# A change to a kernel

A Trainium2 kernel in raw Bass. Each change is traced through the code before it is run; then its result is given, and at the end why.

## The inputs

From the reference program:

~~~python
kernel_name = 'mk_recurrent_d1_jaxref_r4_da2846'
_drawn_inputs = setup_inputs
def setup_inputs(seed: int=0):
    np.random.seed(seed)
    _w = jnp.asarray
    def _L0_attn_setup():
        import jax, jax.numpy as jnp
        import numpy as np
        D_IN = 512
        D_OUT = 512
        NUM_HEADS = 16
        HEAD_DIM = D_OUT // NUM_HEADS
        BLOCK_SIZE = 512
        BATCH = 4
        key = jax.random.key(seed)
        k_x, k_q, k_k, k_v, k_o = jax.random.split(key, 5)
        scale = 1.0 / np.sqrt(D_IN)
        return {'x': jax.random.normal(k_x, (BATCH, BLOCK_SIZE, D_IN), dtype=jnp.float32), 'Wq': jax.random.normal(k_q, (D_OUT, D_IN), dtype=jnp.float32) * scale, 'Wk': jax.random.normal(k_k, (D_OUT, D_IN), dtype=jnp.float32) * scale, 'Wv': jax.random.normal(k_v, (D_OUT, D_IN), dtype=jnp.float32) * scale, 'Wo': jax.random.normal(k_o, (D_OUT, D_OUT), dtype=jnp.float32) * scale}
    _L0_attn_in = _L0_attn_setup()
    def _L0_ffn_setup():
        import jax, jax.numpy as jnp
        import numpy as np
        B, S, D, H = (4, 512, 512, 2048)
        def fwht(x):
            orig_shape = x.shape
            n = orig_shape[-1]
            x = x.reshape(-1, n)
            h = 1
            while h < n:
                xb = x.reshape(-1, n // (2 * h), 2, h)
                a = xb[:, :, 0, :]
                b = xb[:, :, 1, :]
                x = jnp.stack([a + b, a - b], axis=2).reshape(-1, n)
                h *= 2
            scale = jnp.asarray(1.0 / np.sqrt(n), dtype=x.dtype)
            return (x * scale).reshape(orig_shape)
        key = jax.random.key(seed)
        kx, k1, k2, k3 = jax.random.split(key, 4)
        x = jax.random.normal(kx, (B, S, D), dtype=jnp.float32)
        W1 = jax.random.normal(k1, (H, D), dtype=jnp.float32) * (1.0 / np.sqrt(D))
        W2 = jax.random.normal(k2, (D, H), dtype=jnp.float32) * (1.0 / np.sqrt(H))
        W3 = jax.random.normal(k3, (H, D), dtype=jnp.float32) * (1.0 / np.sqrt(D))
        return {'x': x, 'W1': W1, 'W2': W2, 'W3': W3}
    _L0_ffn_in = _L0_ffn_setup()
    _d = {'L0_attn_x': _L0_attn_in['x'], 'L0_attn_Wq': _L0_attn_in['Wq'], 'L0_attn_Wk': _L0_attn_in['Wk'], 'L0_attn_Wv': _L0_attn_in['Wv'], 'L0_attn_Wo': _L0_attn_in['Wo'], 'L0_ffn_W1': _L0_ffn_in['W1'], 'L0_ffn_W2': _L0_ffn_in['W2'], 'L0_ffn_W3': _L0_ffn_in['W3']}
    _x0 = _d['L0_attn_x']
    _d['L0_attn_x'] = jax.random.normal(jax.random.fold_in(jax.random.key(seed), 1), (2, 1024, 512), dtype=_x0.dtype)
    del _x0
    return _d
def setup_inputs(seed=0):
    import zlib
    import numpy as np
    out = dict(_drawn_inputs(seed))
    spreads = {}
    factors = {}
    for name, (base, spread) in spreads.items():
        noise = np.random.default_rng([zlib.crc32(name.encode()), seed]).standard_normal(out[name].shape)
        drawn = base * np.exp(spread * noise) if base else spread * noise
        out[name] = jnp.asarray(drawn.astype(out[name].dtype))
    for name, factor in factors.items():
        out[name] = (out[name] * factor).astype(out[name].dtype)
    return out
~~~

## The kernel

This version passes the check below. Parts that the changes do not touch are left out, as marked.

~~~python
import concourse.bass as bass
from concourse import mybir
from contextlib import ExitStack
import itertools
F32 = mybir.dt.float32
F32R = mybir.dt.float32r
F16 = mybir.dt.float16
BF16 = mybir.dt.bfloat16
ALU = mybir.AluOpType
ACT = mybir.ActivationFunctionType
AX = mybir.AxisListType
P = 128
B, S, D = 2, 1024, 512
HID = 2048
NH, DH = 16, 32
KT = D // P
JT = HID // P
NT = S // P
W = 512
NC = S // W
TPC = W // P
# ... lines 22 to 36 left out
VN = 2 * DH + 1
STACK = 3 * DH
# ... lines 39 to 41 left out
NS = len(STEPS)
MAX_ORDER = [7, 0, 5, 1, 6, 2, 4, 3]
NE = 4
SLOTS = NH * NS
DRAIN = 6
CT_AT = 0
# ... lines 48 to 67 left out
GROUPS = 4
LAST_SLAB_AT = 4
LAST_PAIR_AT = 3
GMM = 3 * KT
# ... lines 72 to 81 left out
BUSY_FIRST, BUSY_LAST = 33, 6
STATS_AT = [(0, 1), (1, 1)]
# ... lines 84 to 89 stand in the diff
    even, last = SLOTS - NS, SLOTS + 2
    if g < even:
        return FFN_PRE + (g + 1) // NS * GROUPS * GMM + sum(FFN_SHARE[:(g + 1) % NS])
    done = FFN_PRE + even * GROUPS * GMM // NS
# ... lines 94 to 96 left out
def build(nc, x, wq, wk, wv, wo, w1w3, w2, hadamard, out):
# ... lines 98 to 103 left out
    with ctx:
        def sb(name, shape, dt, stack=ctx):
            return stack.enter_context(nc.sbuf_tensor(name, shape, dt))
        def bank(name, banks=1):
            return ctx.enter_context(nc.psum_tensor(name, [P, banks, W], F32))
        def sem(name):
            return ctx.enter_context(nc.semaphore(name))
# ... lines 111 to 113 left out
        v_unscale = sb("v_unscale", [P, KT], F32)
# ... lines 115 to 119 left out
        ctx_nat = sb("ctx_nat", [P, NT, D], F32)
        w13 = sb("w13", [P, 2, D], F32)
# ... lines 122 to 125 left out
        var, std, rstd, tmp = (sb(n, [P, NT], F32) for n in ("var", "std", "rstd", "tmp"))
        w13_scale, w13_half, w13_unscale = (sb(n, [P, JT], F32) for n in ("w13_scale", "w13_half", "w13_unscale"))
# ... lines 128 to 133 stand in the diff
            hidden = sb("hidden", [P, JT, S], F32, r)
        with ExitStack() as r:
            w16_hi = [sb(f"w16_{m}_hi", [P, 2 * KT, D], F16, r)[:, 0:KT, :] for m in range(2)]
            w16_lo = [sb(f"w16_{m}_lo", [P, 2 * KT, D], F16, r)[:, 0:KT, :] for m in range(2)]
# ... lines 138 to 140 left out
        wv_hi = sb("wv_hi", [P, KT, D], F16)
        wv_lo = sb("wv_lo", [P, KT, D], F16)
        wht_in = [sb(f"wht_in{i}", [P, JT, P], F32) for i in range(2)]
        with ExitStack() as r:
            xb = sb("xb", [P, NT, D], F32, r)
        with ExitStack() as r:
# ... lines 147 to 152 stand in the diff
            widths = [min(W, (c + 1) * W - k * P) for c, k in STEPS]
            with ExitStack() as q:
                xt_hi = sb("xt_hi", [P, KT, S], F32R, q)
                xt_lo = sb("xt_lo", [P, KT, S], F32R, q)
            p_hi = [sb(f"p_hi{s}", [P, widths[s]], F16, r) for s in range(NS)]
            p_lo = [sb(f"p_lo{s}", [P, widths[s]], F16, r) for s in range(NS)]
# ... lines 159 to 190 left out
            o_sb = [sb(f"o_sb{i}", [P, TPC, VN], F32, r) for i in range(NC)]
            rden = [sb(f"rden{i}", [P, TPC], F32, r) for i in range(NC)]
            with ExitStack() as q:
                qk_st16.insert(0, sb("qk16_st0", [P, 2, 2 * S], F16, q))
            qk_st.insert(0, sb("qk_st0", [P, 2, S], F32R, r))
        q_st = [[t[:, 0, 0:S] for t in stacks] for stacks in (qk_st, qk_st16)]
# ... lines 197 to 204 stand in the diff
        g_lo.append(sb("g_lo1", [P, JT // 2, D], F16))
        sb("room_after_g_lo1", [P, JT // 2 * D - 2 * P], F16)
        h_hi = [sb(f"h_hi{i}", [P, JT // 2, P], F16) for i in range(2)]
        w2_hi = [sb(f"w2_hi{i}", [P, D], F32R)[:] for i in range(2)]
        w2_lo = [sb(f"w2_lo{i}", [P, D], F32R)[:] for i in range(2)]
        h_lo = [sb(f"h_lo{i}", [P, JT // 2, P], F16) for i in range(2)]
        x_in = [sb(f"x_in{i}", [P, D], F32) for i in range(2)]
        y = [sb(f"y{i}", [P, D], F32) for i in range(2)]
        F = [bank("f0"), bank("f1")]
        SB = [bank("s0"), bank("s1")]
        M = bank("m", 2)
        X = bank("xs")
        O = bank("o")
# ... lines 218 to 232 left out
        wo_in, wo_hi_done, wo_lo_done = sem("wo_in"), sem("wo_hi_done"), sem("wo_lo_done")
# ... lines 234 to 236 left out
        ones_ready, ssq_ready = sem("ones_ready"), sem("ssq_ready")
        stack_in = [sem(f"stack_in{i}") for i in range(3)]
        max_ps, max_done, mt_ps, m_hi_done, m_lo_done, m_in = (
            sem(n) for n in ("max_ps", "max_done", "mt_ps", "m_hi_done", "m_lo_done", "m_in"))
        scores_ps, exp_done, mask_done, p_hi_done, p_lo_done, pv_done = (
            sem(n) for n in ("scores_ps", "exp_done", "mask_done", "p_hi_done", "p_lo_done", "pv_done"))
        max_begun, mask_begun = sem("max_begun"), sem("mask_begun")
# ... lines 244 to 249 stand in the diff
        w13_stored, w13_back = sem("w13_stored"), [sem(f"w13_back{i}") for i in range(2)]
        ffn_ps, tanh_done, gate_done, hidden_done = (
            sem(n) for n in ("ffn_ps", "tanh_done", "gate_done", "hidden_done"))
        ct_ps, ct_hi_done, ct_lo_done, attn_ps, attn_done = (
            sem(n) for n in ("ct_ps", "ct_hi_done", "ct_lo_done", "attn_ps", "attn_done"))
# ... lines 255 to 280 left out
        def after(e, s, count):
            if count > 0:
                e.wait_ge(s, count)
# ... lines 284 to 323 left out
        def max_parts(t):
            half = (t + 1) * P // 2
# ... lines 326 to 374 left out
        def _(sp):
# ... lines 376 to 478 left out
            def heads(b):
                n0 = b * NH
# ... lines 481 to 504 left out
                for half in range(2):
# ... lines 506 to 519 stand in the diff
                if b == 0:
                    for a in range(0, JT, 2):
# ... lines 522 to 525 left out
                        half, at = divmod(a, JT // 2)
                        for part, src in ((0, g_hi), (1, g_lo)):
                            sp.dma_start(g_dram[part, :, a:a + 2, :], src[half][:, at:at + 2, :]
                                         ).then_inc(g_stored, 16)
                else:
                    sp.wait_ge(g_stored, JT * 16)
                    sp.wait_ge(pv_done, B * NH * NS)
                    for half in range(2):
# ... lines 534 to 539 stand in the diff
                    sp.wait_ge(y_done[i], tp + (b * NT // 2 + 1))
                    sp.dma_start(out[b, bass.ds((tp * 2 + i) * P, P), :], y[i][:]).then_inc(y_stored[i], 16)
                def turn_x16(t):
                    sp.wait_ge(xn_lo_done, t + 1)
                    for dst, src in ((x16_hi, xn_hi), (x16_lo, xn_lo)):
                        sp.dma_start_transpose(dst[:, :, t * P:(t + 1) * P], src[:, t % TPC, :]
                                               ).then_inc(x16_in[t // TPC], 16)
                sp.wait_ge(ctx_done, (b + 1) * NH * NC)
                load_x(0, 0)
# ... lines 549 to 554 stand in the diff
                    for i in range(2):
                        store_y(tp, i)
                        load_x(tp * 2 + (i + 2), i)
                        if b + 1 < B:
                            for t in TURN_AT.get((tp, i), ()):
# ... lines 560 to 584 left out
        def _(pool):
# ... lines 586 to 596 left out
            def slab_step(s, st, half, part):
                if s == D // P - 1:
                    src, dst = (wht_in[1], wht_in[0]) if st % 2 == 0 else (wht_in[0], wht_in[1])
                elif s == 2 and st >= 2:
                    src, dst = (wht_in[0], wht_in[1]) if st % 2 == 0 else (wht_in[1], wht_in[0])
                else:
                    src, dst = (wht_in[s % 2], wht_mid) if st % 2 == 0 else (wht_mid, wht_in[s % 2])
# ... lines 604 to 680 left out
            for b in range(B):
# ... lines 682 to 684 left out
                if b == 0:
                    pool.memset(ones_r[:].bitcast(F32), 1.0).then_inc(ones_ready, 1)
# ... lines 687 to 692 stand in the diff
                if b == 0:
                    for piece in range(4):
# ... lines 695 to 699 left out
        def _(act):
            def split_weight(b, i):
                act.wait_ge(weight_in[i % 5], weights_loaded(b, i))
                m, kt = divmod(i, KT)
                if b == 0:
                    act.activation(w_hi[m][:, kt, :], raw[i % 5], ACT.Copy).then_inc(split_hi, 1)
# ... lines 706 to 708 left out
            def split_wv(b, kt):
                act.wait_ge(wv_scaled, b * KT + kt + 1)
                act.activation(wv_hi[:, kt, :], wv_raw[:, kt, :], ACT.Copy, scale=WV_TOP).then_inc(wv_hi_done, 1)
# ... lines 712 to 715 left out
            def root(b, half):
                c = slice(half * TPC, (half + 1) * TPC)
                act.wait_ge(var_done, 2 * b + half + 1)
                act.activation(std[:, c], var[:, c], ACT.Sqrt).then_inc(sqrt_done, 1)
            def xt(b, t):
# ... lines 721 to 727 stand in the diff
                act.activation(xn_hi[:, t % TPC, :], xb[:, t, :], ACT.Copy, scale=X_TOP).then_inc(xn_hi_done, 1)
            def x16(b, t):
                act.wait_ge(xt_lo_done, t + 1)
                act.activation(x16_hi[:, :, t * P:(t + 1) * P], xt_bank(t).rearrange("p (k c) -> p k c", k=KT),
                               ACT.Copy, scale=X_TOP).then_inc(x16_hi_done, 1)
# ... lines 733 to 838 left out
            def w13_squares(n):
# ... lines 840 to 844 left out
                act.activation(scan_tile(n) if n else w13_hi[0][:], scan_tile(n), ACT.Square,
                               accum_out=w13_ssq[:, n:n + 1]).then_inc(w13_sum, 1)
            def w2_squares(slab, piece):
# ... lines 848 to 858 left out
                if slab < 2:
                    act.activation(SB[1][:, 0, :], v[:, piece * W:(piece + 1) * W], ACT.Square,
                                   accum_out=w2_ssq[:, column:column + 1]).then_inc(w2_sum, 1)
                else:
                    act.activation(squares[:], v[:, piece * 2 * D:(piece + 1) * 2 * D], ACT.Square,
                                   scale=1.0 if slab == 2 else 4.0,
                                   accum_out=w2_ssq[:, column:column + 1]).then_inc(w2_sum, 1)
# ... lines 866 to 883 left out
            def heads(b):
                n0 = b * NH
# ... lines 886 to 889 left out
                for g in range(SLOTS + DRAIN):
# ... lines 891 to 906 left out
                    for m in range(2):
                        if b == 0 and s == SCALE_AT[m] and j + 1 < NH:
                            scale_w13(n0 + j + 1, m)
                        if b == 0 and s == HIGH_AT[m] and j + 1 < NH:
# ... lines 911 to 918 stand in the diff
                    act.wait_ge(attn_ps, b * NT + t - 1)
                act.activation(ct_hi[t % 2][:], ct_bank(t).rearrange("p (k c) -> p k c", k=KT),
                               ACT.Copy).then_inc(ct_hi_done, 1)
            def tail(b):
                def hidden_hi(t, halves=(0, 1)):
                    for i in halves:
                        act.wait_ge(h_used[i], 1 + t + b * NT)
                        act.activation(h_hi[i][:], hidden[:, i * (JT // 2):(i + 1) * (JT // 2), bass.ds(t * P, P)],
                                       ACT.Copy).then_inc(h_hi_done[i], 1)
                def w2_high(a):
                    act.wait_ge(w2_in[a % 5], (a // 5 + 1) * 16)
                    if a >= 2:
                        act.wait_ge(had_ps, a - 1)
# ... lines 932 to 938 stand in the diff
                        act.activation(g_hi[a // (JT // 2)][:, a % (JT // 2), :], had_bank(a), ACT.Copy,
                                       scale=g_scale[:, a:a + 1]).then_inc(g_hi_done, 1)
                        if a + 2 < JT:
                            w2_high(a + 2)
# ... lines 943 to 952 stand in the diff
                        w2_high(1)
                    if t == NT - 2:
# ... lines 955 to 960 stand in the diff
                    act.wait_ge(y_stored[i], 1 + (tp + b * NT // 2) * 16)
                    act.activation(y[i][:], F[i][:, 0, :], ACT.Tanh, scale=g_back[:, 0:1]).then_inc(silu_t, 1)
# ... lines 963 to 965 left out
                for tp in range(NT // 2 - 1):
                    for i in range(2):
                        hidden_hi(tp * 2 + (i + 1))
                        gate(tp, i)
                        if b + 1 < B and (tp, i) in NORM_AT:
                            root(b + 1, NORM_AT.index((tp, i)))
                        if b + 1 < B:
                            for t in TURN_AT.get((tp, i), ()):
# ... lines 974 to 976 left out
                if b + 1 < B:
# ... lines 978 to 997 left out
        def _(dve):
# ... lines 999 to 1036 left out
            def normalise(b, half):
# ... lines 1038 to 1045 left out
                dve.reciprocal(tmp[:, c], std[:, c]).then_inc(newton, 1)
                dve.wait_ge(newton, 4 * n + 1)
                dve.scalar_tensor_tensor(tmp[:, c], tmp[:, c], 0.5, var[:, c], ALU.mult, ALU.mult).then_inc(newton, 1)
                dve.wait_ge(newton, 4 * n + 2)
                dve.scalar_tensor_tensor(tmp[:, c], std[:, c], 0.5, tmp[:, c], ALU.mult, ALU.add).then_inc(newton, 1)
                dve.wait_ge(newton, 4 * n + 3)
                dve.reciprocal(rstd[:, c], tmp[:, c]).then_inc(newton, 1)
                dve.wait_ge(newton, 4 * n + 4)
                for t in tiles:
                    dve.tensor_scalar(xb[:, t, :], xb[:, t, :], mv[:, t, 0:1], rstd[:, t:t + 1],
                                      ALU.subtract, ALU.mult).then_inc(xn_done, 1)
            def xt(b, t):
                dve.wait_ge(xt_hi_done, b * NT + t + 1)
# ... lines 1059 to 1064 stand in the diff
                                         ALU.mult, ALU.subtract).then_inc(xn_lo_done, 1)
            def x16(b, t):
                dve.wait_ge(x16_hi_done, x16_no(b, t))
                at = (slice(None), slice(None), slice(t * P, (t + 1) * P))
                dve.scalar_tensor_tensor(x16_lo[at], xt_bank(t).rearrange("p (k c) -> p k c", k=KT), X_TOP,
                                         x16_hi[at], ALU.mult, ALU.subtract).then_inc(x16_lo_done, 1)
            def scale_of_w13(n):
                at = (slice(None), tiles_of(n))
                power, scale = (v[at].bitcast(mybir.dt.int32) for v in (w13_pow, w13_scale))
                dve.wait_ge(w13_sum_ps, n + 1)
                dve.tensor_scalar(power, w13_sum_bank(n).bitcast(mybir.dt.int32), 1, 0x7F800000,
                                  ALU.logical_shift_right, ALU.bitwise_and).then_inc(w13_scale_step, 1)
# ... lines 1077 to 1086 left out
            def scale_of_g():
                power, scale = (v[:].bitcast(mybir.dt.int32) for v in (w2_power, w2_scale))
# ... lines 1089 to 1110 left out
            def scale_of_qk():
                power, scale = (v[:].bitcast(mybir.dt.int32) for v in (qk_power, qk_scale))
# ... lines 1113 to 1204 left out
            def maxima_lo(n):
                dve.wait_ge(m_hi_done, n + 1)
                if n < NH:
                    dve.scalar_tensor_tensor(m_lo[:], X[0:NT, 0, 0:P], -1.0, m_hi[:].bitcast(F32), ALU.mult,
                                             ALU.subtract).then_inc(m_lo_done, 1)
                else:
                    dve.scalar_tensor_tensor(m16_lo[:], X[0:NT, 0, 0:P], -1.0 / M_TOP, m16_hi[:], ALU.mult,
                                             ALU.subtract).then_inc(m_lo_done, 1)
            def probs_lo(q):
# ... lines 1214 to 1216 left out
                dve.tensor_tensor(p_lo[s][:], expd[q % NE][:, 0:end - need], p_hi[s][:], ALU.subtract
                                  ).then_inc(p_lo_done, 1)
            def split_wo(b, kt):
# ... lines 1220 to 1230 stand in the diff
                dve.reciprocal(rden[c][:], o_sb[c][:, :, 2 * DH]).then_inc(rden_done, 1)
            def gate(n, c):
                dve.wait_ge(tanh_done, n * NC + c + 1)
                dve.scalar_tensor_tensor(hidden_part(n, c), hidden_part(n, c), 1.0, F[0][:], ALU.add, ALU.mult
                                         ).then_inc(gate_done, 1)
            def hide(n, c):
                dve.wait_ge(gate_done, n * NC + c + 1)
                dve.wait_ge(ffn_ps, n * GROUPS + 2 * c + 2)
                dve.scalar_tensor_tensor(hidden_part(n, c), hidden_part(n, c), H_BACK, F[1][:], ALU.mult, ALU.mult
                                         ).then_inc(hidden_done, 1)
            def heads(b):
                n0 = b * NH
                for g in range(SLOTS + DRAIN):
# ... lines 1244 to 1260 left out
                    if g - 1 in MT_PLAN:
                        maxima_lo(n0 + MT_PLAN[g - 1])
                        if b == 0 and MT_PLAN[g - 1] - 1 in SUM_PLAN:
                            scale_of_w13(SUM_PLAN[MT_PLAN[g - 1] - 1])
# ... lines 1265 to 1272 stand in the diff
                                  ct_hi[t % 2][:].bitcast(F32), ALU.subtract).then_inc(ct_lo_done, 1)
            def tail(b):
                def hidden_lo(t, halves=(0, 1)):
                    for i in halves:
                        dve.wait_ge(h_hi_done[i], t + (b * NT + 1))
                        dve.tensor_tensor(h_lo[i][:],
                                          hidden[:, i * (JT // 2):(i + 1) * (JT // 2), bass.ds(t * P, P)],
                                          h_hi[i][:], ALU.subtract).then_inc(h_lo_done[i], 1)
# ... lines 1281 to 1286 left out
                def g_low(pair):
                    for a in (2 * pair, 2 * pair + 1):
                        dve.wait_ge(g_hi_done, a + 1)
                        dve.scalar_tensor_tensor(g_lo[a // (JT // 2)][:, a % (JT // 2), :], had_bank(a),
                                                 g_scale[:, a:a + 1], g_hi[a // (JT // 2)][:, a % (JT // 2), :],
                                                 ALU.mult, ALU.subtract
                                                 ).then_inc(g_lo_done, 1)
                        if a + 2 < JT:
                            w2_low(a + 2)
# ... lines 1296 to 1303 stand in the diff
                        w2_low(1)
# ... lines 1305 to 1308 left out
                def finish(tp, i):
# ... lines 1310 to 1313 left out
                    dve.wait_ge(silu_a[i], 1 + tp + (b * NT // 2 + 1))
                    dve.tensor_tensor(y[i][:].unsqueeze(1), y[i][:].unsqueeze(1), ctx_nat[:, bass.ds(t, 1), :],
                                      ALU.mult).then_inc(silu_s, 1)
                    dve.wait_ge(silu_s, t + (b * NT + 1))
                    dve.wait_ge(x_again[i], (tp + (b * NT // 2 + 1)) * 16)
# ... lines 1319 to 1323 left out
                dve.wait_ge(attn_done, (b + 1) * NT)
                for tp in range(NT // 2 - 1):
                    for i in range(2):
                        hidden_lo(tp * 2 + (i + 1))
                        finish(tp, i)
                        if b + 1 < B and (tp, i) in STATS_AT:
                            statistics(b + 1, STATS_AT.index((tp, i)))
# ... lines 1331 to 1336 stand in the diff
                finish(NT // 2 - 1, 0)
                if b + 1 < B:
# ... lines 1339 to 1344 left out
                else:
                    dve.wait_ge(x_again[1], B * (NT // 2) * 16)
# ... lines 1347 to 1364 left out
        def _(pe):
            begin_at_one(pe, *h_used)
            def three(o, a_hi, a_lo, b_hi, b_lo, first, last):
                pe.matmul(o, a_hi, b_hi, start=first, stop=False)
                pe.matmul(o, a_hi, b_lo, start=False, stop=False)
                return pe.matmul(o, a_lo, b_hi, start=False, stop=last)
            def transpose_xn(b, t):
# ... lines 1372 to 1374 left out
                for kt in range(KT):
                    mm = pe.transpose(xt_bank(t)[:, kt * P:(kt + 1) * P], xb[:, t, kt * P:(kt + 1) * P],
# ... lines 1377 to 1381 left out
            def project(b):
                def first_groups():
                    def products(g, p, kts=range(KT)):
# ... lines 1385 to 1389 left out
                        for kt in kts:
# ... lines 1391 to 1394 left out
                            mm = pe.matmul(group_bank(g), w[:, kt, r * P:(r + 1) * P], v[:, kt, 0:W],
                                           start=p == 0 and kt == 0, stop=p == 2 and kt == KT - 1)
                        return mm
                    if b > 0:
                        pe.wait_ge(silu_a[0], 1 + b * (NT // 2))
                    if b == 0:
# ... lines 1401 to 1406 stand in the diff
                    if b == 0:
                        pe.wait_ge(xt_lo_done, TPC)
# ... lines 1409 to 1412 left out
                def group(g):
# ... lines 1414 to 1430 left out
                    for kt in range(KT):
# ... lines 1432 to 1438 left out
                        mm = three(o, *a, *v, kt == 0, kt == KT - 1)
# ... lines 1440 to 1478 left out
            def transpose_v_scale():
                pe.wait_ge(v_scale_step, 2)
                pe.wait_ge(x16_lo_done, x16_no(0, 7))
                for kt in range(KT):
                    mm = pe.transpose(M[:, 1, kt * P:(kt + 1) * P], v_scale[:, kt * P:(kt + 1) * P], ident[:])
# ... lines 1484 to 1495 left out
            def maxima(n, r):
# ... lines 1497 to 1511 left out
                for at, end in parts:
                    mm = pe.matmul(bank[:, at:end], q[0:STACK, t * P:(t + 1) * P], k[0:STACK, at:end],
                                   start=True, stop=True)
                if masked_by_matmul(n, t):
                    mm = pe.matmul(bank[:, t * P:(t + 1) * P], ident_b[:], causal[:, S - P:S], start=False, stop=True,
# ... lines 1517 to 1531 left out
            def context(q):
# ... lines 1533 to 1541 left out
                for t in range(need // P, end // P):
# ... lines 1543 to 1546 left out
                    mm = pe.matmul(O[:, 0, first + DH:first + VN], p_lo[s][:, at:at + P], v[:, DH:VN], start=False,
# ... lines 1548 to 1550 left out
            def ffn(n, first, end):
                for i in range(first, end):
# ... lines 1553 to 1566 left out
                    mm = pe.matmul(F[m][:, 0, :], w, v, start=k == 0, stop=k == GMM - 1)
                    if k == GMM - 1:
                        mm.then_inc(ffn_ps, 1)
            def heads(b):
                n0 = b * NH
# ... lines 1572 to 1579 left out
                for g in range(SLOTS + DRAIN):
# ... lines 1581 to 1590 left out
                    for first, end in CTX_PLAN.get(g, []):
                        for q in range(first, end):
                            context(n0 * NS + q)
                    if g in MT_PLAN:
                        transpose_maxima(n0 + MT_PLAN[g])
                        if b == 0 and MT_PLAN[g] - 1 in SUM_PLAN:
                            sum_of_squares(SUM_PLAN[MT_PLAN[g] - 1])
# ... lines 1598 to 1604 stand in the diff
                        for t in range(2):
                            transpose_ctx(b, t)
            def transpose_ctx(b, t):
# ... lines 1608 to 1611 left out
                if t == TPC:
                    pe.wait_ge(ctx_done, (b + 1) * NH * NC)
                for kt in range(KT):
                    mm = pe.transpose(ct_bank(t)[:, kt * P:(kt + 1) * P],
                                      ctx_nat[:, t, kt * P:(kt + 1) * P], ident[:])
                mm.then_inc(ct_ps, 1)
            def tail(b):
                def hadamard_128(a):
                    if a == 0:
                        pe.wait_ge(had_ready, 1)
                    if a == 1:
                        pe.wait_ge(o_copied, NH * NC)
                    pe.wait_ge(w2_lo_done, a + 1)
                    if a >= 2:
                        pe.wait_ge(g_lo_done, a - 1)
# ... lines 1627 to 1632 stand in the diff
                    if t == 0:
                        pe.wait_ge(ct_hi_done, b * NT + 1)
                    else:
                        pe.wait_ge(ct_lo_done, b * NT + t + 1)
                    if t >= 2:
                        pe.wait_ge(attn_done, b * NT + t - 1)
                    for kt in range(KT):
                        for w in (wo_hi, wo_lo):
                            pe.matmul(M[:, t % 2, :], ct_hi[t % 2][:, kt, :], w[:, kt, :],
                                      start=kt == 0 and w is wo_hi, stop=False)
                    if t == 0:
                        pe.wait_ge(ct_lo_done, b * NT + 1)
                    for kt in range(KT):
                        mm = pe.matmul(M[:, t % 2, :], ct_lo[t % 2][:, kt, :], wo_hi[:, kt, :],
# ... lines 1647 to 1652 stand in the diff
                    if b == 0 and t >= 1:
                        hadamard_128(2 * t - 2)
                        hadamard_128(2 * t - 1)
                def down(tp, i):
                    t = tp * 2 + i
                    pe.wait_ge(silu_a[i], 1 + tp + b * NT // 2)
                    for h in range(2):
# ... lines 1660 to 1664 left out
                        for k in range(JT // 2):
                            j = h * (JT // 2) + k
                            mm = three(F[i][:, 0, :], h_hi[h][:, k, :], h_lo[h][:, k, :], g_hi[h][:, k, :],
# ... lines 1668 to 1672 left out
                def last_down():
                    pe.wait_ge(silu_a[1], B * (NT // 2))
                    pe.wait_ge(attn_done, B * NT)
                    for i in range(2):
                        ps, cols = last_half(i)
                        for h in range(2):
                            pe.wait_ge(h_lo_done[h], B * NT)
                            for k in range(JT // 2):
                                j = h * (JT // 2) + k
                                mm = three(ps, h_hi[h][:, k, :], h_lo[h][:, k, :], g_hi[h][:, k, cols],
                                           g_lo[h][:, k, cols], j == 0, j == JT - 1)
                        mm.then_inc(last_ps, 1)
# ... lines 1685 to 1690 stand in the diff
                            last_down()
                        else:
                            down(tp, i)
            pe.wait_ge(const_ready, 6)
            for b in range(B):
# ... lines 1696 to 1726 left out
~~~

## The check

Each version is built for the chip and then run in the instruction-level simulator with its race detector on. The run must end, and the outputs must be finite and agree with the reference within bounds. A version can fail by a data race, a semaphore race, a deadlock, NaN or inf, wrong values, a read of memory that it has not written, or a refusal by the build. The simulator fills memory that was never written with NaN and refuses most reads of bytes that still belong to an earlier tile.

## Change 1, to the kernel above

~~~diff
--- before.py
+++ after.py
@@ -84,6 +84,9 @@
 NORM_AT = [(1, 0), (2, 0)]
 TURN_AT = {(1, 1): (0, 1), (2, 0): (2, 3), (2, 1): (4, 5)}
 TURN_LAST = (6, 7)
+CT_TOP = 32.0
+CT16_AT = {-2: 0, -1: 1, 0: 2, 1: 3}
+WO_SUM_AT, WO_SCALE_AT = (1, 0), (1, 1)
 TURNED = 2 * TPC * 16
 FFN_ALL = NH * GROUPS * GMM
 def ffn_upto(g):
@@ -128,6 +131,8 @@
         g_scale = sb("g_scale", [P, JT], F32)
         w2_power, w2_scale, h_top, h_top_back, g_back = (
             sb(n, [P, 1], F32) for n in ("w2_power", "w2_scale", "h_top", "h_top_back", "g_back"))
+        wo_power, wo_back, wo_scale, wo_ssq = (sb(n, [P, w], F32) for n, w in (
+            ("wo_power", 1), ("wo_back", 1), ("wo_scale", KT), ("wo_ssq", 2)))
         qk_power, qk_scale, qk_back, qk_ssq = (sb(n, [P, w], F32) for n, w in (
             ("qk_power", 2), ("qk_scale", 2), ("qk_back", 1), ("qk_ssq", 4)))
         with ExitStack() as r:
@@ -147,6 +152,11 @@
             qk_st = [sb(f"qk_st{i}", [P, 2, S], F32R, r) for i in (1, 2)]
         with ExitStack() as r:
             qk_st16 = [sb(f"qk16_st{i}", [P, 2, 2 * S], F16, r) for i in (1, 2)]
+        with ExitStack() as r:
+            wo16, ct16 = [], [[], []]
+            for part in ("hi", "lo"):
+                wo16.append(sb(f"wo16_{part}", [P, KT, D], F16, r))
+                ct16[0].append(sb(f"ct16_0_{part}", [P, TPC, KT, P], F16, r))
         wo_hi = sb("wo_hi", [P, KT, D], F32R)
         wo_lo = sb("wo_lo", [P, KT, D], F32R)
         with ExitStack() as r:
@@ -197,8 +207,12 @@
         k_st = [[t[:, 1, 0:S] for t in stacks] for stacks in (qk_st, qk_st16)]
         g_hi = [sb(f"g_hi{i}", [P, JT // 2, D], F16) for i in range(2)]
         g_lo = [sb("g_lo0", [P, JT // 2, D], F16)]
+        with ExitStack() as r:
+            wo_ones = sb("wo_ones", [P, P], F32, r)
         xn_hi = sb("xn_hi", [P, TPC, D], F16)
         xn_lo = sb("xn_lo", [P, TPC, D], F16)
+        with ExitStack() as r:
+            ct16[1] = [sb(f"ct16_1_{part}", [P, TPC, KT, P], F16, r) for part in ("hi", "lo")]
         ct_hi = [sb(f"ct_hi{i}", [P, KT, P], F32R) for i in range(2)]
         ct_lo = [sb(f"ct_lo{i}", [P, KT, P], F32R) for i in range(2)]
         sb("room_for_x16", [P, 2 * KT, S], F16)
@@ -244,6 +258,9 @@
         o_copied, rden_done, sum_done, ctx_done = (
             sem(n) for n in ("o_copied", "rden_done", "sum_done", "ctx_done"))
         x16_hi_done, x16_lo_done = sem("x16_hi_done"), sem("x16_lo_done")
+        cn_hi_done, cn_lo_done, ct_in = sem("cn_hi_done"), sem("cn_lo_done"), [sem(f"ct_in{t}") for t in range(NT)]
+        wo_ones_ready, wo_sum, wo_sum_ps, wo_scale_step = (
+            sem(n) for n in ("wo_ones_ready", "wo_sum", "wo_sum_ps", "wo_scale_step"))
         xn_hi_done, xn_lo_done, x16_in = sem("xn_hi_done"), sem("xn_lo_done"), [sem(f"x16_in{i}") for i in range(NC)]
         w13_scaled, w13_sum, w13_sum_ps, w13_scale_step, scan_in = sem("w13_scaled"), sem("w13_sum"), sem("w13_sum_ps"), sem("w13_scale_step"), [sem(f"scan_in{i}") for i in range(3)]
         w13_in, w13_hi_done, w13_lo_done = sem("w13_in"), sem("w13_hi_done"), sem("w13_lo_done")
@@ -506,14 +523,22 @@
                     after(sp, wo_lo_done, b * KT + 2 * half if half else 0)
                     sp.dma_start(w13[:], wo[half * 2 * P:(half + 1) * 2 * P, :].rearrange("(k p) d -> p k d", p=P)
                                  ).then_inc(wo_in, 16)
-                sp.wait_ge(p_lo_done, (n0 + NH) * NS)
+                if b > 0:
+                    sp.wait_ge(scores_ps, (n0 + NH - 1) * NS)
+                    for t in range(TPC):
+                        turn_ctx(t)
                 if b == 0:
+                    sp.wait_ge(p_lo_done, (n0 + NH) * NS)
                     sp.wait_ge(wht_stored, D // P * 16)
                     for a in range(3):
                         load_w2b(a)
                     sp.wait_ge(wo_lo_done, (b + 1) * KT)
                     for a in range(3, 5):
                         load_w2b(a)
+            def turn_ctx(t):
+                sp.wait_ge(cn_lo_done, t + 1)
+                for dst, src in zip(ct16[t // TPC], (xn_hi, xn_lo)):
+                    sp.dma_start_transpose(dst[:, t % TPC, :, :], src[:, t % TPC, :]).then_inc(ct_in[t], 16)
             def load_w2b(a):
                 sp.dma_start(raw[a % 5], w2b_dram[a]).then_inc(w2_in[a % 5], 16)
             def tail(b):
@@ -534,6 +559,10 @@
                         for part, dst in ((0, g_hi), (1, g_lo)):
                             sp.dma_start(dst[half][:], g_dram[part, :, half * (JT // 2):(half + 1) * (JT // 2), :]
                                          ).then_inc(g_in[half], 16)
+                        if half == 0:
+                            sp.wait_ge(ffn_ps, (B * NH - 1) * GROUPS)
+                            for t in range(TPC, NT):
+                                turn_ctx(t)
                 def load_x(t, i):
                     sp.dma_start(x_in[i][:], x[b, bass.ds(t * P, P), :]).then_inc(x_again[i], 16)
                 def store_y(tp, i):
@@ -549,6 +578,7 @@
                 load_x(1, 1)
                 if b + 1 < B:
                     sp.wait_ge(attn_ps, (b + 1) * NT)
+                    sp.wait_ge(wo_sum, 2)
                     load_first(b + 1)
                     sp.wait_ge(ffn_ps, (b + 1) * NH * GROUPS)
                 for tp in range(NT // 2 - 1):
@@ -687,6 +717,7 @@
                     pool.memset(w13_ssq[:], 0.0).then_inc(ssq_ready, 1)
                     pool.memset(w2_ssq[:], 0.0).then_inc(ssq_ready, 1)
                     pool.memset(qk_ssq[:], 0.0).then_inc(ssq_ready, 1)
+                    pool.memset(wo_ssq[:], 0.0).then_inc(ssq_ready, 1)
                     pool.wait_ge(xn_done, NT)
                     transform_slab(0)
                     transform_slab(1)
@@ -721,7 +752,26 @@
                 act.wait_ge(xt_ps, b * NT + t + 1)
                 act.activation(xt_hi[:, :, t * P:(t + 1) * P], xt_bank(t).rearrange("p (k c) -> p k c", k=KT),
                                ACT.Copy).then_inc(xt_hi_done, 1)
+            def ctx_high(t):
+                act.wait_ge(ctx_done, (B * NH - 1) * NC + 1 if t < TPC else B * NH * NC)
+                if t == 0:
+                    for half in x16_in:
+                        act.wait_ge(half, TURNED)
+                if t == TPC:
+                    for landed in ct_in[0:TPC]:
+                        act.wait_ge(landed, 32)
+                act.activation(xn_hi[:, t % TPC, :], ctx_nat[:, t, :], ACT.Copy, scale=CT_TOP).then_inc(cn_hi_done, 1)
+            def wo_squares():
+                act.wait_ge(ssq_ready, 4)
+                act.wait_ge(wo_lo_done, KT)
+                for k in range(2):
+                    after(act, wo_sum, k)
+                    act.activation(xn_lo[:, 0:2, :].rearrange("p k d -> p (k d)"),
+                                   wo_hi[:, 2 * k:2 * k + 2, :].rearrange("p k d -> p (k d)").bitcast(F32),
+                                   ACT.Square, accum_out=wo_ssq[:, k:k + 1]).then_inc(wo_sum, 1)
             def xn_high(t):
+                if t == 0:
+                    act.wait_ge(wo_sum_ps, 1)
                 act.wait_ge(xn_done, NT + (t + 1))
                 if t >= TPC:
                     act.wait_ge(x16_in[0], TURNED)
@@ -911,8 +961,10 @@
                             w13_high(n0 + j + 1, m)
                     if g - 1 in MT_PLAN:
                         maxima_hi(n0 + MT_PLAN[g - 1])
-                    if 0 <= g - SLOTS - CT_AT - 1 < 2:
+                    if b == 0 and 0 <= g - SLOTS - CT_AT - 1 < 2:
                         ct_high(b, g - SLOTS - CT_AT - 1)
+                    if b > 0 and g - SLOTS in CT16_AT:
+                        ctx_high(CT16_AT[g - SLOTS])
             def ct_high(b, t):
                 act.wait_ge(ct_ps, b * NT + t + 1)
                 if t >= 2:
@@ -932,7 +984,8 @@
                     act.activation(w2_hi[a % 2], raw[a % 5], ACT.Copy).then_inc(w2_hi_done, 1)
                 def attn_copy(t):
                     act.wait_ge(attn_ps, b * NT + t + 1)
-                    act.activation(ctx_nat[:, t, :], M[:, t % 2, :], ACT.Copy).then_inc(attn_done, 1)
+                    act.activation(ctx_nat[:, t, :], M[:, t % 2, :], ACT.Copy, scale=1.0 if b == 0 else wo_back[:, 0:1]
+                                   ).then_inc(attn_done, 1)
                 def g_high(pair):
                     for a in (2 * pair, 2 * pair + 1):
                         act.wait_ge(had_ps, a + 1)
@@ -943,10 +996,14 @@
                 if b == 0:
                     act.wait_ge(pv_done, NH * NS)
                     act.wait_ge(g_scale_step, 9)
+                else:
+                    act.wait_ge(wo_scale_step, 7)
+                    for t in range(TPC, NT):
+                        ctx_high(t)
                 for t in range(NT):
                     if t >= 1:
                         attn_copy(t - 1)
-                    if t + 2 < NT:
+                    if b == 0 and t + 2 < NT:
                         ct_high(b, t + 2)
                     if b == 0 and t == 0:
                         w2_high(0)
@@ -955,6 +1012,8 @@
                         hidden_hi(0, (0,))
                     if b == 0 and t >= 1:
                         g_high(t - 1)
+                    if b == 0 and t == NT - 1:
+                        wo_squares()
                 attn_copy(NT - 1)
                 def gate(tp, i):
                     act.wait_ge(h_used[1], 1 + tp * 2 + (i + 1 + b * NT))
@@ -1059,6 +1118,28 @@
                 at = (slice(None), slice(None), slice(t * P, (t + 1) * P))
                 dve.tensor_tensor(xt_lo[at], xt_bank(t).rearrange("p (k c) -> p k c", k=KT),
                                   xt_hi[at].bitcast(F32), ALU.subtract).then_inc(xt_lo_done, 1)
+            def ctx_low(t):
+                dve.wait_ge(cn_hi_done, t + 1)
+                dve.scalar_tensor_tensor(xn_lo[:, t % TPC, :], ctx_nat[:, t, :], CT_TOP, xn_hi[:, t % TPC, :],
+                                         ALU.mult, ALU.subtract).then_inc(cn_lo_done, 1)
+            def scale_of_wo():
+                back, power = (v[:].bitcast(mybir.dt.int32) for v in (wo_back, wo_power))
+                dve.wait_ge(wo_sum_ps, 1)
+                dve.tensor_reduce(wo_back[:], X[:, 0, 0:2], axis=AX.X, op=ALU.add).then_inc(wo_scale_step, 1)
+                dve.wait_ge(wo_scale_step, 1)
+                dve.tensor_scalar(back, back, 1, 0x7F800000, ALU.logical_shift_right, ALU.bitwise_and
+                                  ).then_inc(wo_scale_step, 1)
+                dve.wait_ge(wo_scale_step, 2)
+                dve.tensor_scalar(power, back, 0x7F800000, 0, ALU.bitwise_xor, ALU.bitwise_or
+                                  ).then_inc(wo_scale_step, 1)
+                dve.wait_ge(wo_scale_step, 3)
+                dve.tensor_scalar(wo_power[:], wo_power[:], 2.0 ** -50, 2.0 ** 76, ALU.mult, ALU.min
+                                  ).then_inc(wo_scale_step, 1)
+                dve.wait_ge(wo_scale_step, 4)
+                dve.reciprocal(wo_back[:], wo_power[:]).then_inc(wo_scale_step, 1)
+                dve.tensor_scalar(wo_scale[:], v_unscale[:], wo_power[:, 0:1], None, ALU.mult).then_inc(wo_scale_step, 1)
+                dve.wait_ge(wo_scale_step, 5)
+                dve.tensor_scalar(wo_back[:], wo_back[:], 1.0 / CT_TOP, None, ALU.mult).then_inc(wo_scale_step, 1)
             def xn_low(t):
                 dve.wait_ge(xn_hi_done, t + 1)
                 dve.scalar_tensor_tensor(xn_lo[:, t % TPC, :], xb[:, t, :], X_TOP, xn_hi[:, t % TPC, :],
@@ -1220,11 +1301,13 @@
                 if kt == 0:
                     dve.wait_ge(scores_ps, (b * NH + NH - 1) * NS)
                 dve.wait_ge(wo_in, (b * 2 + kt // 2 + 1) * 16)
-                dve.tensor_scalar(wo_hi[:, kt, :], w13[:, kt % 2, :], v_unscale[:, kt:kt + 1], None, ALU.mult
-                                  ).then_inc(wo_hi_done, 1)
+                if b == 0:
+                    hi, lo, minus, scale = wo_hi[:, kt, :], wo_lo[:, kt, :], wo_hi[:, kt, :].bitcast(F32), v_unscale
+                else:
+                    hi, lo, minus, scale = wo16[0][:, kt, :], wo16[1][:, kt, :], wo16[0][:, kt, :], wo_scale
+                dve.tensor_scalar(hi, w13[:, kt % 2, :], scale[:, kt:kt + 1], None, ALU.mult).then_inc(wo_hi_done, 1)
                 dve.wait_ge(wo_hi_done, b * KT + kt + 1)
-                dve.scalar_tensor_tensor(wo_lo[:, kt, :], w13[:, kt % 2, :], v_unscale[:, kt:kt + 1],
-                                         wo_hi[:, kt, :].bitcast(F32), ALU.mult, ALU.subtract
+                dve.scalar_tensor_tensor(lo, w13[:, kt % 2, :], scale[:, kt:kt + 1], minus, ALU.mult, ALU.subtract
                                          ).then_inc(wo_lo_done, 1)
             def denominators(n, c):
                 dve.wait_ge(o_copied, n * NC + c + 1)
@@ -1265,8 +1348,10 @@
                         if b == 0 and MT_PLAN[g - 1] - 1 == W2_SUM_AT:
                             scale_of_g()
                             scale_of_qk()
-                    if 0 <= g - SLOTS - CT_AT - 1 < 2:
+                    if b == 0 and 0 <= g - SLOTS - CT_AT - 1 < 2:
                         ct_low(b, g - SLOTS - CT_AT - 1)
+                    if b > 0 and g - SLOTS in CT16_AT:
+                        ctx_low(CT16_AT[g - SLOTS])
             def ct_low(b, t):
                 dve.wait_ge(ct_hi_done, b * NT + t + 1)
                 dve.tensor_tensor(ct_lo[t % 2][:], ct_bank(t).rearrange("p (k c) -> p k c", k=KT),
@@ -1296,8 +1381,12 @@
                 if b == 0:
                     dve.wait_ge(hidden_done, NH * NC)
                     dve.wait_ge(g_scale_step, 9)
+                    dve.memset(wo_ones[:], 1.0).then_inc(wo_ones_ready, 1)
+                else:
+                    for t in range(TPC, NT):
+                        ctx_low(t)
                 for t in range(NT):
-                    if t + 2 < NT:
+                    if b == 0 and t + 2 < NT:
                         ct_low(b, t + 2)
                     if b == 0 and t == 0:
                         w2_low(0)
@@ -1331,6 +1420,8 @@
                         if b + 1 < B and (tp, i) in NORM_AT:
                             normalise(b + 1, NORM_AT.index((tp, i)))
                         if b + 1 < B:
+                            if (tp, i) == WO_SCALE_AT:
+                                scale_of_wo()
                             for t in TURN_AT.get((tp, i), ()):
                                 xn_low(t)
                 hidden_lo(NT - 1)
@@ -1401,6 +1492,7 @@
                         pe.wait_ge(xt_hi_done, TPC)
                     else:
                         pe.wait_ge(x16_in[0], TURNED)
+                        pe.wait_ge(wo_scale_step, 1)
                     for kt in range(KT):
                         for g in range(2):
                             products(g, 0, [kt])
@@ -1598,7 +1690,7 @@
                         if b == 0 and MT_PLAN[g] - 1 == W2_SUM_AT:
                             sum_of_w2()
                     some_ffn(ffn_upto(g) - kept, ffn_upto(g))
-                    if g == SLOTS + CT_AT:
+                    if b == 0 and g == SLOTS + CT_AT:
                         pe.wait_ge(ctx_done, (n0 + NH - 1) * NC + 1)
                         pe.wait_ge(max_done, (n0 + NH) * NT)
                         pe.wait_ge(m_lo_done, n0 + NH)
@@ -1627,6 +1719,18 @@
                     pe.matmul(had_bank(a), had_r[:], w2_hi[a % 2], start=True, stop=False)
                     pe.matmul(had_bank(a), had_r[:], w2_lo[a % 2], start=False, stop=True
                               ).then_inc(had_ps, 1)
+                def attention_out16(t):
+                    if t == 0:
+                        pe.wait_ge(max_done, (b + 1) * NH * NT)
+                        pe.wait_ge(wo_lo_done, (b + 1) * KT)
+                    pe.wait_ge(ct_in[t], 32)
+                    if t >= 2:
+                        pe.wait_ge(attn_done, b * NT + t - 1)
+                    hi, lo = ct16[t // TPC]
+                    for kt in range(KT):
+                        mm = three(M[:, t % 2, :], hi[:, t % TPC, kt, :], lo[:, t % TPC, kt, :], wo16[0][:, kt, :],
+                                   wo16[1][:, kt, :], kt == 0, kt == KT - 1)
+                    mm.then_inc(attn_ps, 1)
                 def attention_out(t):
                     if t == 0:
                         pe.wait_ge(wo_lo_done, (b + 1) * KT)
@@ -1647,6 +1751,9 @@
                                        start=False, stop=kt == KT - 1)
                     mm.then_inc(attn_ps, 1)
                 for t in range(NT):
+                    if b > 0:
+                        attention_out16(t)
+                        continue
                     attention_out(t)
                     if t + 2 < NT:
                         transpose_ctx(b, t + 2)
@@ -1685,6 +1792,10 @@
                 pe.wait_ge(hidden_done, (b + 1) * NH * NC)
                 for tp in range(NT // 2):
                     for i in range(2):
+                        if b == 0 and (tp, i) == WO_SUM_AT:
+                            pe.wait_ge(wo_ones_ready, 1)
+                            pe.wait_ge(wo_sum, 2)
+                            pe.matmul(X[:, 0, 0:2], wo_ones[:], wo_ssq[:], start=True, stop=True).then_inc(wo_sum_ps, 1)
                         if b + 1 < B and tp * 2 + i == NT - 1:
                             pe.wait_ge(attn_done, (b + 1) * NT)
                         if b + 1 == B and tp * 2 + i == NT - 1:
~~~

### Trace

1. Hunks in order.
 - Constants: CT_TOP, CT16_AT, and the slots for the Wo sum and scale.
 - SBUF: wo_power, wo_back, wo_scale, wo_ssq. wo16 and ct16[0] share an address with wo_hi/wo_lo, wo_ones with xn_hi, ct16[1] with ct_hi/ct_lo.
 - Semaphores: cn_hi_done, cn_lo_done, ct_in[8], wo_ones_ready, wo_sum, wo_sum_ps, wo_scale_step.
 - SP: turn_ctx(0..3) at the end of heads for b=1, p_lo_done wait kept only for b=0, turn_ctx(4..7) between the g reloads, and wo_sum before load_first.
 - Pool: a fourth ssq memset.
 - ACT: ctx_high, wo_squares, a wait in xn_high, the attn_copy scale, and the b branches.
 - DVE: ctx_low, scale_of_wo, split_wo for b=1, the wo_ones memset.
 - PE: wo_scale_step before first_groups, attention_out16, the sum matmul in X, ctx transposes only for b=0.

2. Layout of wo16/ct16[0]. Each tile is 4096 bytes per partition; the order is wo16_hi, ct16_0_hi, wo16_lo, ct16_0_lo, in all 16384. wo_hi and wo_lo are 8192 each, also 16384, so nothing protrudes. The same base also carries xb and stacks 1 and 2, each 16384.

3. Do the b=1 writes there hit live data? split_wo at kt=0 waits `scores_ps, (b * NH + NH - 1) * NS`, and SP waits the same count before turn_ctx(0). That is head 14 finished; head 15 is index 15 % 3 = 0, which is stack 0, outside this region. The float32 Wo was last read in b=0. Its attention reads are covered by attn_ps, and wo_squares' read by `sp.wait_ge(wo_sum, 2)` before load_first(1) refills xb. That added wait is exactly what the new reader needs.

4. wo_squares. Input is wo_hi[:, 2k:2k+2], 1024 elements; output xn_lo[:, 0:2, :], 1024 f16. wo_ssq is initialised by Pool and `ssq_ready, 4` covers the fourth memset. k=1 waits wo_sum 1, so the repeated scratch write is ordered. It runs at t=7 of the b=0 tail, after pv_done and the attention counts, so head readers of those bytes have finished. xn_low(0) follows xn_hi_done, which ACT raises later in its queue.

5. wo_ones is 512 bytes under xn_hi. DVE memsets it after hidden_done and after its own final denominators, which waited o_copied. PE waits wo_ones_ready 1 and wo_sum 2. Could xn_high(0) destroy it too early? `act.wait_ge(wo_sum_ps, 1)` for t == 0 closes that.

6. X bank. The matmul writes X[:, 0, 0:2] at (1,0), after down(0,*). Earlier readers are the maxima splits (m_lo_done) and possibly the transpose or Hadamard banks. PE had waited ct_lo_done 8, and down needs the last g_lo and h_lo. The reader is tensor_reduce at (1,1); `pe.wait_ge(wo_scale_step, 1)` precedes first_groups of b=1. No circular wait appears: DVE reaches scale_of_wo after finish(1,1), which needs down(1,1), which stands after the sum on PE; PE's wait stands later still.

7. scale_of_wo counts: reduce 1, shift/and 2, xor 3, mult/min 4, reciprocal 5, wo_scale 6, final wo_back 7. Each dependent read waits 1, 2, 3, 4 or 5. The Trainium skill says of VectorE that DRAIN does not make a same-engine read-after-write safe. split_wo reads wo_scale without naming count 6. However, normalise at (2,0) waits newton increments from later DVE instructions, and the VectorE queue is strict FIFO, so count 6 is behind them. ACT waits 7 before using wo_back.

8. Values. With v_unscale = u the sum of squares is about 512·u². For u = 1 its exponent field is 136, the shift gives 68, the xor 187, hence 2^60, times 2^-50 = 2^10. Wo of deviation 0.044 becomes 45, peak near 250: f16 is comfortable. wo_back = 2^-10/32 undoes both factors. ctx times 32 overflows only beyond 2047; the scaled V is not printed in full, but a scaling meant for f16 splits gives no sign of that size. The hi/lo three-product sum retains roughly float32 accuracy.

9. ctx first half. ctx_high(0) at g = SLOTS-2 waits `(B * NH - 1) * NC + 1` = 63 of ctx_done and both x16_in at 128, so the x transposes have finished reading xn_hi. ctx_low waits cn_hi_done t+1; SP waits cn_lo_done t+1; ct_in[t] gets 2×16 = 32, each tile on its own semaphore. Could ACT wait for its own later work? Head 15 chunk 0 is steps 0 to 3, slots SLOTS-12 to SLOTS-9, seven slots earlier. The CTX plan and the copy slots are left out; the printed distance suggests no cycle.

10. Do xn_hi/xn_lo overlap a buffer that head 15 still uses? By printed sizes, g_hi and g_lo0 occupy 0..24576, xn 24576..32768, ct_hi/ct_lo 32768..40960. p_hi/p_lo total 4608 elements each, 18432 bytes together if placed at the start, below xn. xt is used only for b=0. The buffers of lines 159 to 190 are left out and cannot be placed; nothing printed shows an overlap.

11. Second half. ctx_high(4) waits ct_in[0:4] at 32, so neither xn tile is overwritten under a DMA; ctx_low(4) follows cn_hi_done 5. SP's turn_ctx(4..7) comes after pv_done for everything and ffn_ps 31·4 = 124. PE produces these in heads, before its tail, so no cycle. ct16[1] fills 4·2048 = 8192 bytes in two parts, matching ct_hi/ct_lo and stopping before room_for_x16. What the ffn_ps wait guards is left out.

12. attention_out16. M is free through max_done 256; wo16 is complete through wo_lo_done 8; each t waits ct_in[t] at 32. Banks alternate t % 2 with attn_done 8+t-1 from t=2. attn_copy overwrites ctx_nat[t] only after attn_ps, which follows ct_in and cn_lo_done, hence both readers. ACT issues ctx_high(4..7) before attn_copy(0), and PE's first product does not depend on attn_copy: no cycle.

13. Removed waits. The b=1 p_lo_done wait on SP preceded only the b=0 loads; the g reload has its own pv_done. PE's b=1 m_lo_done and ctx_done protected transposes no longer issued. The transposes all run on SP, so only one transpose stream exists. Fourteen semaphores are added.

14. No printed fault survives. The riskiest access is ctx_high's write to xn_hi while head 15 is running, closed for printed users by ctx_done 63 and x16_in 128; overlap with left-out buffers remains the doubt. The forecast is a pass, with a data race as the main alternative.

Verdict before the run: it passes the check (chance of passing: 66 in 100).

### Result

The version passed the check.

## Why change 1 passed

A near version read memory that it had not written, or went out of bounds:

~~~text
RuntimeError: Attempt to read data for sbuf tensor wo_hi (id: 63) accessed memory that's potentially conflicting with
  - xb (line 109, 
~~~

From that version to this one:

~~~diff
--- before.py
+++ after.py
@@ -579,4 +579,5 @@
                 if b + 1 < B:
                     sp.wait_ge(attn_ps, (b + 1) * NT)
+                    sp.wait_ge(wo_sum, 2)
                     load_first(b + 1)
                     sp.wait_ge(ffn_ps, (b + 1) * NH * GROUPS)
@@ -1012,4 +1013,6 @@
                     if b == 0 and t >= 1:
                         g_high(t - 1)
+                    if b == 0 and t == NT - 1:
+                        wo_squares()
                 attn_copy(NT - 1)
                 def gate(tp, i):
@@ -1024,6 +1027,4 @@
                         hidden_hi(tp * 2 + (i + 1))
                         gate(tp, i)
-                        if b == 0 and tp + i == 0:
-                            wo_squares()
                         if b + 1 < B and (tp, i) in NORM_AT:
                             root(b + 1, NORM_AT.index((tp, i)))
~~~

The easiest place to break is the new late reader of `wo_hi`. `wo_squares` reads it on ACT in the b=0 tail, while `load_first(b + 1)` refills `xb`; both tiles are allocated at the same base, and each 16384-byte span (`xb`, or `wo_hi` with `wo_lo`) covers the other.

Before this change the last readers of `wo_hi` were the products in `attention_out`, and `sp.wait_ge(attn_ps, (b + 1) * NT)` covered them. It does not cover a read made by ACT. In the near version `wo_squares()` stood after `gate(0, 0)` with no SP wait on its result, so the refill could take the bytes first. The message names exactly this pair: a read of `wo_hi` whose memory potentially conflicts with `xb`.

The passing version adds `sp.wait_ge(wo_sum, 2)` before `load_first`. Both ACT squares must have completed, since each increments `wo_sum` once. It also moves the squares to t == NT - 1, before the last `attn_copy`, which likely shortens the wait on SP. The wait alone, without the move, is not run.

The rule comes from the code's aliasing and from the stated check: most reads of bytes now belonging to another tile, made under the old name, are refused.

The trace in hindsight. The forecast was right. Step 3 decided it: it names `wo_squares`' read, the refill of `xb` and the added `wo_sum` wait. Step 3's choice of stack 0 for the last head rests on an index that is not printed. Steps 9 and 10 rest on the left-out step list and buffers, with the placement of `p_hi` and `p_lo` assumed; step 6 rests on a left-out bank choice for the Hadamard products, and step 8 on the unprinted scaling of V. The pass settles, for the simulator's run, the doubt about `xn_hi` overlapping live buffers, the f16 range and the possible cycles. It settles nothing about the chip.

To carry over. When a change adds a reader on another engine to a tile whose bytes are later refilled under another name, check that the refilling queue waits on that reader's own completion count or on a count that proves it, not only on the earlier readers' count.
